# A change to a kernel

A Trainium2 kernel in raw Bass. Each change is traced through the code before it is run; then its result is given, and at the end why.

## The inputs

From the reference program:

~~~python
kernel_name = 'mk_gnn_preln_d2_gnn_r8_460af6'
~~~

The reference program's inputs, by name, type and shape:

~~~text
x: float32 [1250, 512]
src: int32 [21250]
dst: int32 [21250]
node_vec1: float32 [1250, 1]
L0_gnn_f_w1: float32 [64, 16]
L0_gnn_f_b1: float32 [16]
L0_gnn_f_w2: float32 [16, 16]
L0_gnn_f_b2: float32 [16]
L0_gnn_s1_w: float32 [4, 16, 512]
L0_gnn_s1_b: float32 [4, 512]
L0_gnn_b1_w: float32 [4, 16, 512]
L0_gnn_b1_b: float32 [4, 512]
L0_gnn_wq: float32 [4, 512, 512]
L0_gnn_bq: float32 [4, 512]
L0_gnn_wk: float32 [4, 512, 512]
L0_gnn_bk: float32 [4, 512]
L0_gnn_wv: float32 [4, 512, 512]
L0_gnn_bv: float32 [4, 512]
L0_gnn_wo: float32 [4, 512, 512]
L0_gnn_bo: float32 [4, 512]
L0_gnn_s2_w: float32 [4, 16, 512]
L0_gnn_s2_b: float32 [4, 512]
L0_gnn_b2_w: float32 [4, 16, 512]
L0_gnn_b2_b: float32 [4, 512]
L0_gnn_m_w1: float32 [4, 512, 512]
L0_gnn_m_b1: float32 [4, 512]
L0_gnn_m_w2: float32 [4, 512, 512]
L0_gnn_m_b2: float32 [4, 512]
L1_gnn_W1: float32 [512, 512]
L1_gnn_b1: float32 [512]
L1_gnn_W2: float32 [512, 512]
L1_gnn_b2: float32 [512]
~~~

## The kernel

This version passes the check below. Parts that the changes do not touch are left out, as marked.

~~~python
from contextlib import ExitStack
import concourse.bass as bass
from concourse import mybir
ALU = mybir.AluOpType
ACT = mybir.ActivationFunctionType
F32 = mybir.dt.float32
F32R = mybir.dt.float32r
F16 = mybir.dt.float16
BF16 = mybir.dt.bfloat16
I32 = mybir.dt.int32
AX_X = mybir.AxisListType.X
N = 1250
D = 512
E = 21250
L = 4
H = 4
# ... lines 17 to 19 left out
T = 125
NT = N // T
W = 2 * T
NC = NT // 2
KD = D // 128
# ... lines 25 to 28 left out
UNITS = 2 * H
EPS = 1e-5
SCALE = DH ** -0.5
BIG = 1e38
FLOOR = 1e30
MAGIC = 1.5 * 2.0 ** 23
# ... lines 35 to 41 stand in the diff
    counts_dram = nc.dram_tensor("counts_scratch", [N, N], F32, kind="Internal").ap()
    q_dram = nc.dram_tensor("q_scratch", [NC, 128, KD * W], F32, kind="Internal").ap()
    bias_dram = nc.dram_tensor("edge_bias_scratch", [N, N], F32, kind="Internal").ap()
    with ExitStack() as ctx:
        at = [(nc.sbuf_base + 31) // 32 * 32]
        def place(name, shape, dt, where):
            return nc.alloc_sbuf_tensor_at(name, shape, dt, offset=where)
        def region(nbytes):
            start = at[0]
            at[0] += (nbytes + 31) // 32 * 32
            assert at[0] <= nc.sbuf_usable_end, at[0]
            return start
        def sb(name, shape, dt=F32):
            n = 1
            for k in shape[1:]:
                n *= k
            return place(name, shape, dt, region(n * (2 if dt in (F16, BF16) else 4)))
        def sem(name):
            return ctx.enter_context(nc.semaphore(name))
        z = sb("z", [T, NT, D])
        r_kv = region(2 * 4 * KD * N + 2 * 4 * NT * D)
        kT = place("kT", [128, 2, KD, N], F32R, r_kv)
        V = place("V", [T, 2, NT, D], F32R, r_kv + 2 * 4 * KD * N)
        pbuf = sb("pbuf", [T, 2 * N])
# ... lines 66 to 89 stand in the diff
        ident = sb("ident", [128, 128])
        cols = sb("cols", [128, 3 * L * KD + KD])
        eps = sb("eps", [T, 1])
        stats = sb("stats", [T, 2, 6])
        mv = sb("mv", [T, 2, 2])
        lnv = sb("lnv", [T, 2])
        r0 = sb("r0", [T, 2])
        nt_a = sb("nt_a", [T, 2])
        nt_b = sb("nt_b", [T, 2])
        nt_c = sb("nt_c", [T, 2])
        rstd = sb("rstd", [T, 2])
        ztmp = sb("ztmp", [T, 2, D])
        nmx = sb("nmx", [T, 2])
        den = sb("den", [T, 2])
        dmx = sb("dmx", [T, 2])
        rden = sb("rden", [T, 2])
# ... lines 106 to 110 left out
        def packer(start, end):
            cur = [start]
            def pack(name, shape, dt=F32):
# ... lines 114 to 119 left out
                return place(name, shape, dt, here)
            return pack
        kv_end = r_kv + 2 * 4 * (KD * N + NT * D)
        late = packer(r_kv, kv_end)
        counts = late("counts", [T, NT, N])
# ... lines 125 to 131 stand in the diff
        early = packer(r_kv, kv_end)
        early2 = packer(r_bt, r_bt + 2 * 4 * N)
        embT = early2("embT", [2 * NFREQ, N])
        h1T = early("h1T", [C, N])
        oh_src = early("oh_src", [T, QUAD, N], BF16)
        oh_dst = early("oh_dst", [T, QUAD, T + 1], BF16)
        iota16 = early("iota16", [T, N], F16)
        iota_i = early("iota_i", [T, N], I32)
        zeros16 = early("zeros16", [T, D], BF16)
# ... lines 141 to 143 left out
        nb = early("nb", [2 * NFREQ, N])
        ph = early("ph", [2 * NFREQ, N])
# ... lines 146 to 151 left out
        ct = pbuf[:, 0:N]
# ... lines 153 to 168 left out
        ps = ctx.enter_context(nc.psum_tensor("ps", [128, 8, 512], F32))
        psf = ps[:, :, :].rearrange("p b n -> p (b n)")
        ps_S = psf[0:T, 0:N]
        ps_sb = ps[0:T, 0:4, :].rearrange("p (u a) n -> p u a n", u=2)
        ps_T = ps[:, 3:6, :]
        ps_yT = ps[:, 4:6, :]
        ps_q = ps[:, 6:8, :]
        s = {}
        for name in ("x_ld edge_ld small_ld brow_ld ident consts edge_f edge_t edgeT brow_t cols emb_u emb_r emb_f emb emb_h "
                     "h1 cond_mm condT rm rel cand cand_t red red_t tab prefix tabi onehot oh_used ct_mm ct ct_deg ct_t ct_e "
# ... lines 179 to 185 stand in the diff
        block = ctx.enter_context(nc.Block())
        def rows(ap2):
            return ((0, LOW_ROWS), (LOW_ROWS, T))
        def settled(eng):
            eng.sem_inc(s["settled"], 1)
        @block.sync
        def _(sp):
# ... lines 193 to 196 left out
            sp.dma_start(nb[:, :], node_vec1.rearrange("n a -> a n").to_broadcast([2 * NFREQ, N])).then_inc(s["small_ld"], 16)
# ... lines 198 to 201 left out
            for i, b in enumerate((bq, bk, m_b1)):
                sp.dma_start(brow[i * L * KD:(i + 1) * L * KD, :], b.rearrange("l (k p) -> (l k) p", p=128)).then_inc(s["brow_ld"], 16)
            sp.dma_start(brow[3 * L * KD:3 * L * KD + KD, :], g_b1.rearrange("(k p) -> k p", p=128)).then_inc(s["brow_ld"], 16)
            for t in range(NT):
                sp.dma_start(z[:, t, :], x[t * T:(t + 1) * T, :]).then_inc(s["x_ld"], 16)
            def load_w(slot, w, name):
                sp.dma_start(slot, w.rearrange("(k p) n -> p k n", p=128)).then_inc(s[name], 16)
            def lay(w, l):
# ... lines 210 to 219 stand in the diff
                    sp.dma_start(lnw[q:q + C, 0, :], lay(sw, l)).then_inc(s["ldLN"], 16)
                    sp.dma_start(lnw[q + C:q + C + 1, 0, :], row(sbias, l)).then_inc(s["ldLN"], 16)
                    sp.dma_start(lnw[q:q + C, 1, :], lay(bw, l)).then_inc(s["ldLN"], 16)
                    sp.dma_start(lnw[q + C:q + C + 1, 1, :], row(bbias, l)).then_inc(s["ldLN"], 16)
            def load_o(l):
# ... lines 225 to 232 stand in the diff
                    start = g * W + u * T + a
                    view = bias_dram[bass.ds(start, b - a), :] if not isinstance(g, int) else bias_dram[start:start + b - a, :]
                    sp.dma_start(bt[a:b, u, :], view).then_inc(s[f"st{u}"], 16)
# ... lines 236 to 244 stand in the diff
            with sp.Fori(0, NT) as t:
                sp.wait_ge(s["bdone"], t + 1)
# ... lines 247 to 258 stand in the diff
                sp.wait_ge(s["lnS"], 2 * l + 1)
                settled(sp)
                load_ln(l, s2_w, s2_b, b2_w, b2_b)
                with sp.Fori(0, NC - 1) as g:
                    G = l * NC + g
                    sp.wait_ge(s["qg"], AHEAD + H * (G + 1))
                    sp.dma_start(qc_flat, q_view(g + 1)).then_inc(s["q_ld"], 16)
                    for u in range(2):
                        sp.wait_ge(s["ttr"], AHEAD + (UNITS * G + UNITS - 1 + u))
                        load_bias(g + 1, u)
                sp.wait_ge(s["lnS"], 2 * l + 2)
# ... lines 270 to 289 stand in the diff
                    load_o(l + 1)
# ... lines 291 to 296 stand in the diff
            for c in range(NC):
                if c:
                    sp.wait_ge(s["g_xz"], c)
# ... lines 300 to 306 left out
        def _(pool):
            g = nc.gpsimd
            for name in AHEAD_OF:
# ... lines 310 to 314 left out
            g.iota(iota_i[:, :], pattern=[[1, N]], base=0, channel_multiplier=0).then_inc(s["consts"], 1)
# ... lines 316 to 336 left out
            g.memset(lnw[:, :, :], 0.0).then_inc(s["consts"], 1)
            pool.wait_ge(s["consts"], 12)
            g.memset(condS[:, :].bitcast(F32), 0.0).then_inc(s["consts"], 1)
# ... lines 340 to 345 stand in the diff
                g.tensor_scalar(blk_max[:, :, :], cblk[:, :, :], 1.0, None, ALU.max).then_inc(s["bmax"], 1)
                pool.wait_ge(s["bst_out"], AHEAD + t * 16)
                settled(pool)
# ... lines 349 to 352 left out
            def split_ln(i):
                pool.wait_ge(s["ldLN"], 192 * (i + 1))
                pool.wait_ge(s["sb"], AHEAD + NC * i)
                settled(pool)
                g.tensor_copy(lnS[:, :, :], lnw[:, :, :]).then_inc(s["lnhi"], 1)
                pool.wait_ge(s["lnhi"], i + 1)
                settled(pool)
                q = slice(32, 32 + C + 1)
                g.tensor_tensor(lnS[q, :, :], lnw[q, :, :], lnS[q, :, :].bitcast(F32), ALU.subtract).then_inc(s["lnS"], 1)
                pool.wait_ge(s["lnS"], i + 1)
                settled(pool)
            def cond_chunk(f, c):
                pool.wait_ge(s["sb"], AHEAD + f)
                settled(pool)
                g.tensor_copy(condc[:, :], condS[:, bass.ds(c * W, W)].bitcast(F32)).then_inc(s["condc"], 1)
            def q_head(G, h):
                pool.wait_ge(s["q_ld"], 16 * (G + 1))
                settled(pool)
                g.tensor_copy(qg[:, 0, h, :], qc[:, h, :]).then_inc(s["qgh"], 1)
                pool.wait_ge(s["qgh"], H * G + h + 1)
                settled(pool)
                g.tensor_tensor(qg[:, 1, h, :], qc[:, h, :], qg[:, 0, h, :].bitcast(F32), ALU.subtract).then_inc(s["qg"], 1)
# ... lines 375 to 381 stand in the diff
                    g.tensor_copy(vh, ztmp[:, u, :]).then_inc(s["vhi"], 1)
                    pool.wait_ge(s["vhi"], i + 1)
                    g.tensor_tensor(vl, ztmp[:, u, :], vh.bitcast(F32), ALU.subtract).then_inc(s["v_e"], 1)
            pool.wait_ge(s["condS"], 1)
            with pool.Fori(0, L) as l:
                split_ln(2 * l)
                cond_chunk(2 * NC * l, 0)
                with pool.Fori(0, NC - 1) as c:
# ... lines 390 to 395 stand in the diff
                    G = l * NC + g_
                    for h in range(H):
# ... lines 398 to 405 stand in the diff
        def _(act):
            sc = nc.scalar
            act.wait_ge(s["consts"], 14)
            act.wait_ge(s["emb_f"], 1)
            sc.activation(embT[:, :], phr[:, :], ACT.Sin, scale=6.2831850).then_inc(s["emb"], 1)
            act.wait_ge(s["emb_h"], 3)
            act.wait_ge(s["small_ld"], 16 * 5)
            sc.activation(h1T[:, :], psf[0:C, 0:N], ACT.Silu, bias=fb[:, 0:1]).then_inc(s["h1"], 1)
            sc.preload_act_table_set("natural_log_exp_and_others")
            for i, (a, b) in enumerate(COLS):
                act.wait_ge(s["cond_mm"], 3)
                sc.activation(condT[0:C, a:b], psf[0:C, 2048 + a:2048 + b], ACT.Identity, bias=fb[:, 1:2]).then_inc(s["condT"], 1)
            with act.Fori(0, NT) as t:
                act.wait_ge(s["ct_mm"], t + 1)
                act.wait_ge(s["ct_t"], AHEAD + 3 * t)
                act.wait_ge(s["ct_deg"], AHEAD + t)
                sc.activation(ct, ps_S, ACT.Copy).then_inc(s["ct"], 1)
                act.wait_ge(s["cnt_out"], AHEAD + 16 * t)
                for p, (a, b) in enumerate(PIECES):
                    act.wait_ge(s["ct_t"], AHEAD + (t * 3 + p + 1))
                    sc.activation(cblk[:, a:b, :], ps_T[0:T, p, 0:(b - a) * T].rearrange("p (t n) -> p t n", n=T),
                                  ACT.Copy).then_inc(s["ct_e"], 1)
                act.wait_ge(s["bmax"], t + 1)
                sc.activation(blk_ln[:, :, :], blk_max[:, :, :], ACT.Ln).then_inc(s["bln"], 1)
            def rsqrt0(f):
                act.wait_ge(s["stats"], f + 1)
                sc.activation(lnv[:, :], mv[:, :, 1], ACT.Ln, bias=eps[:, :]).then_inc(s["lnv"], 1)
                act.wait_ge(s["lnv"], f + 1)
# ... lines 434 to 457 stand in the diff
                    sc.activation(P[:, u, :], P[:, u, :], ACT.Exp, bias=nmx[:, u:u + 1], scale=-1.0,
                                  accum_out=den[:, u:u + 1]).then_inc(s["exp"], 1)
            def turn_out(U, h, u):
                for i, (a, b) in enumerate(PIECES):
                    act.wait_ge(s["Tp"], AHEAD + 3 * U + i + 1)
                    sc.activation(PT[:, h % 2, 0, a:b, u * T:(u + 1) * T],
                                  ps_T[0:T, i, 0:(b - a) * T].rearrange("p (t n) -> p t n", n=T), ACT.Copy).then_inc(s["Thi"], 1)
            def attn_out(G, h):
                act.wait_ge(s["PV"], H * G + h + 1)
                sc.activation(outTg[:, h, :], ps_q[:, h % 2, 0:W], ACT.Copy).then_inc(s["oT"], 1)
            def attn_group(G, last):
                for k in range(UNITS):
                    h, u = k // 2, k % 2
                    turn_out(UNITS * G + k, h, u)
# ... lines 472 to 478 left out
            F0 = NC
            with act.Fori(0, L) as l:
                f = 2 * NC * l
                rsqrt0(F0 + f)
                with act.Fori(0, NC - 1) as c:
                    yT_out(f + c)
                    rsqrt0(F0 + f + c + 1)
# ... lines 486 to 490 left out
                exp_unit(UNITS * NC * l, 0)
                exp_unit(UNITS * NC * l + 1, 1)
                with act.Fori(0, NC - 1) as g_:
                    attn_group(l * NC + g_, False)
# ... lines 495 to 500 stand in the diff
                    h_out(l, c)
                yT_out(f2 + NC - 1)
                h_out(l, NC - 1)
            fg = 2 * NC * L
            act.wait_ge(s["g_dg"], 1)
            sc.activation(dis_a[:, :], dis_b[:, :], ACT.Ln).then_inc(s["g_dg"], 1)
            act.wait_ge(s["g_dg"], 2)
            sc.activation(dis0[:, :], dis_a[:, :], ACT.Exp, scale=-0.5).then_inc(s["g_dg"], 1)
            for c in range(NC):
                rsqrt0(F0 + fg + c)
                yT_out(fg + c)
            for j in range(KD):
                act.wait_ge(s["g_agd"], j + 1)
                sc.activation(aggT[:, j, :], aggT[:, j, :], ACT.Relu,
                              bias=cols[:, 3 * L * KD + j:3 * L * KD + j + 1]).then_inc(s["g_agT"], 1)
        @block.vector
        def _(dve):
# ... lines 518 to 532 left out
            v.tensor_tensor(phr[:, :], ph[:, :], phr[:, :], ALU.subtract).then_inc(s["emb_f"], 1)
# ... lines 534 to 559 left out
            v.tensor_copy(cols[:, L * KD:], ps[:, 6, L * KD:3 * L * KD + KD]).then_inc(s["cols"], 1)
# ... lines 561 to 587 left out
            v.tensor_tensor(condS[64:64 + C + 1, :], condT[:, :], condS[0:C + 1, :].bitcast(F32), ALU.subtract).then_inc(s["condS"], 1)
            with dve.Fori(0, NT) as t:
# ... lines 590 to 601 left out
                dve.wait_ge(s["ct"], AHEAD + (t + 1))
                v.tensor_reduce(deg[:, bass.ds(t, 1)], ct, AX_X, ALU.add).then_inc(s["ct_deg"], 1)
# ... lines 604 to 615 left out
            def front_norm(f, c):
                dve.wait_ge(s["r0"], f + 1)
                dve.wait_ge(s["stats"], f + 1)
                v.scalar_tensor_tensor(out=nt_a[:, :], in0=mv[:, :, 1], scalar=EPS, in1=r0[:, :], op0=ALU.add,
                                       op1=ALU.mult).then_inc(s["nw"], 1)
                dve.wait_ge(s["nw"], 4 * f + 1)
                v.tensor_tensor(nt_b[:, :], nt_a[:, :], r0[:, :], ALU.mult).then_inc(s["nw"], 1)
                dve.wait_ge(s["nw"], 4 * f + 2)
                v.tensor_scalar(nt_c[:, :], nt_b[:, :], -0.5, 1.5, ALU.mult, ALU.add).then_inc(s["nw"], 1)
                dve.wait_ge(s["nw"], 4 * f + 3)
                v.tensor_tensor(rstd[:, :], nt_c[:, :], r0[:, :], ALU.mult).then_inc(s["nw"], 1)
                dve.wait_ge(s["nw"], 4 * f + 4)
                for u in range(2):
                    e = v.tensor_scalar(xn[:, u, :], tile_of(c, u), mv[:, u, 0:1], rstd[:, u:u + 1], ALU.subtract, ALU.mult)
                e.then_inc(s["xn"], 1)
            def front_mod(f):
                dve.wait_ge(s["sb"], AHEAD + f + 1)
                dve.wait_ge(s["xn"], F0 + f + 1)
                dve.wait_ge(s["yTp"], AHEAD + f)
# ... lines 635 to 642 left out
            F0 = NC
            dve.wait_ge(s["x_ld"], 16 * NT)
            dve.wait_ge(s["ct_t"], AHEAD + 3 * NT)
            for c in range(NC):
                front_stats(c, c)
# ... lines 648 to 656 stand in the diff
                                           op1=ALU.subtract).then_inc(s["k_e"], 1)
            def v_out(l, c):
                dve.wait_ge(s["ldA"], 64 * (l + 1))
                dve.wait_ge(s["v_mm"], l * NC + c + 1)
                dve.wait_ge(s["v_e"], AHEAD + 2 * (l * NC + c))
                for u in range(2):
                    v.tensor_tensor(ztmp[:, u, :], ps_q[0:T, u, :], bvb[:, :], ALU.add).then_inc(s["vt"], 1)
            def score_max(G, U, u, first):
                dve.wait_ge(s["S"], U + 1)
                dve.wait_ge(s[f"st{u}"], 32 * (G + 1))
                if not first:
                    dve.wait_ge(s["Tp"], AHEAD + (3 * (U - 1)))
                settled(dve)
                v.tensor_tensor_reduce(out=P[:, u, :], in0=ps_S, in1=bt[:, u, :], scale=-1.0, scalar=FLOOR,
                                       op0=ALU.add, op1=ALU.min, accum_out=nmx[:, u:u + 1]).then_inc(s["ttr"], 1)
            def normalise(U, u):
                dve.wait_ge(s["exp"], U + 1)
                v.tensor_scalar(dmx[:, u:u + 1], den[:, u:u + 1], 1e-30, None, ALU.max).then_inc(s["dmx"], 1)
                dve.wait_ge(s["dmx"], U + 1)
                v.reciprocal(rden[:, u:u + 1], dmx[:, u:u + 1]).then_inc(s["rden"], 1)
                dve.wait_ge(s["rden"], U + 1)
                v.tensor_scalar(P[:, u, :], P[:, u, :], rden[:, u:u + 1], None, ALU.mult).then_inc(s["P"], 1)
            def turn_low(U, h, u):
                for i, (a, b) in enumerate(PIECES):
                    dve.wait_ge(s["Thi"], 3 * U + i + 1)
                    o = PT[:, h % 2, :, a:b, u * T:(u + 1) * T]
                    v.tensor_tensor(o[:, 1], ps_T[0:T, i, 0:(b - a) * T].rearrange("p (t n) -> p t n", n=T),
                                    o[:, 0].bitcast(F32), ALU.subtract).then_inc(s["Te"], 1)
            def attn_add(l, g_):
                dve.wait_ge(s["ldO"], 32 * (l + 1))
                G = l * NC + g_
                for u in range(2):
                    dve.wait_ge(s["wo_mm"], 2 * G + u + 1)
                    v.tensor_tensor(ztmp[:, u, :], ps_q[0:T, u, :], bob[:, :], ALU.add).then_inc(s["zt"], 1)
                for u in range(2):
                    dve.wait_ge(s["zt"], 2 * G + u + 1)
                    v.tensor_tensor(tile_of(g_, u), tile_of(g_, u), ztmp[:, u, :], ALU.add).then_inc(s["zB"], 1)
            def mlp_add(l, c):
                dve.wait_ge(s["ldM"], 48 * (l + 1))
                a = l * NC + c
                for u in range(2):
                    dve.wait_ge(s["o_mm"], 2 * a + u + 1)
                    v.tensor_tensor(ztmp[:, u, :], ps_q[0:T, u, :], b2b[:, :], ALU.add).then_inc(s["zct"], 1)
                for u in range(2):
                    dve.wait_ge(s["zct"], 2 * a + u + 1)
                    v.tensor_tensor(tile_of(c, u), tile_of(c, u), ztmp[:, u, :], ALU.add).then_inc(s["zC"], 1)
            def attn_chunk(l, g_, last):
                G = l * NC + g_
                for k in range(UNITS):
                    n = k + 2
                    if n < UNITS or not last:
                        score_max(G + n // UNITS, UNITS * G + n, n % 2, False)
                    turn_low(UNITS * G + k, k // 2, k % 2)
                    if n < UNITS or not last:
                        normalise(UNITS * G + n, n % 2)
                attn_add(l, g_)
            dve.wait_ge(s["z0"], NC)
            with dve.Fori(0, L) as l:
                f = 2 * NC * l
                dve.wait_ge(s["zC"], AHEAD + f)
                front_stats(F0 + f, 0)
# ... lines 718 to 728 stand in the diff
                    score_max(l * NC, UNITS * NC * l + u, u, True)
                    normalise(UNITS * NC * l + u, u)
                with dve.Fori(0, NC - 1) as g_:
                    attn_chunk(l, g_, False)
                attn_chunk(l, NC - 1, True)
                dve.wait_ge(s["zB"], AHEAD + f + 2 * NC)
                dve.wait_ge(s["Tp"], AHEAD + 3 * UNITS * NC * (l + 1))
                f2 = 2 * NC * l + NC
# ... lines 737 to 747 stand in the diff
            v.tensor_tensor(dis_a[:, :], dis_b[:, :], dis0[:, :], ALU.mult).then_inc(s["g_dg"], 1)
            dve.wait_ge(s["g_dg"], 4)
            v.tensor_tensor(dis_a[:, :], dis_a[:, :], dis0[:, :], ALU.mult).then_inc(s["g_dg"], 1)
            dve.wait_ge(s["g_dg"], 5)
            v.tensor_scalar(dis_b[:, :], dis_a[:, :], -0.5, 1.5, ALU.mult, ALU.add).then_inc(s["g_dg"], 1)
            dve.wait_ge(s["g_dg"], 6)
            v.tensor_tensor(dis[:, :], dis_b[:, :], dis0[:, :], ALU.mult).then_inc(s["g_dg"], 1)
            dve.wait_ge(s["g_dg"], 7)
            for t in range(NT):
                e = v.tensor_scalar(diags[:, t * T:(t + 1) * T], ident[0:T, 0:T], dis[:, t:t + 1], None, ALU.mult)
            e.then_inc(s["g_diag"], 1)
            dve.wait_ge(s["g_cnt"], 16 * NT)
            for t in range(NT):
                e = v.tensor_tensor(counts[:, t, t * T:(t + 1) * T], counts[:, t, t * T:(t + 1) * T], ident[0:T, 0:T], ALU.add)
            e.then_inc(s["g_A"], 1)
            fg = 2 * NC * L
            dve.wait_ge(s["zC"], AHEAD + fg)
            for c in range(NC):
                dve.wait_ge(s["g_x"], 32 * (c + 1))
                v.tensor_tensor(z[:, 2 * c:2 * c + 2, :], z[:, 2 * c:2 * c + 2, :], xs[:, :, :], ALU.add).then_inc(s["g_xz"], 1)
                dve.wait_ge(s["g_xz"], c + 1)
                front_stats(F0 + fg + c, c)
                front_norm(F0 + fg + c, c)
# ... lines 771 to 776 stand in the diff
                                    ALU.mult).then_inc(s["g_hs"], 1)
            dve.wait_ge(s["g_bc"], 1)
            v.tensor_copy(disb[:, :], psf[:, 0:N]).then_inc(s["g_disb"], 1)
            dve.wait_ge(s["g_disb"], 1)
            for j in range(KD):
                dve.wait_ge(s["g_ag"], j + 1)
                o = 1536 * (j % 2)
                v.tensor_tensor(aggT[:, j, :], psf[:, o:o + N], disb[:, :], ALU.mult).then_inc(s["g_agd"], 1)
            for t in range(NT):
                dve.wait_ge(s["g_hs_mm"], NT + t + 1)
                v.tensor_scalar(hs[:, t, :], ps_q[0:T, t % 2, :], dis[:, t:t + 1], None, ALU.mult).then_inc(s["g_hs"], 1)
# ... lines 788 to 794 left out
        def _(pe):
            mm = nc.tensor.matmul
# ... lines 797 to 814 left out
            for a, b in COLS:
                mm(psf[0:C, a:b], fw1[:, :], embT[:, a:b], start=True, stop=True).then_inc(s["emb_h"], 1)
            pe.wait_ge(s["h1"], 1)
            pe.wait_ge(s["cols"], 1)
            pe.wait_ge(s["tabi"], 1)
            pe.wait_ge(s["edgeT"], 1)
            for a, b in COLS:
                mm(psf[0:C, 2048 + a:2048 + b], fw2[:, :], h1T[:, a:b], start=True, stop=True).then_inc(s["cond_mm"], 1)
            pe.wait_ge(s["consts"], 14)
            pe.wait_ge(s["condT"], 3)
            mm(ps[0:T, 7, :], zeros16[:, 0:T], zeros16[:, :], start=True, stop=True).then_inc(s["oh_used"], QUAD)
            with pe.Fori(0, NT) as t:
                quads = pe.value_load(tab[0:1, bass.ds(t + NT, 1)], min_val=1, max_val=EC // QUAD + 1)
                before = pe.value_load(tab[0:1, bass.ds(t + 2 * NT, 1)], min_val=0, max_val=(EC // QUAD + 1) * NT)
                pe.wait_ge(s["ct"], AHEAD + t)
# ... lines 830 to 842 left out
                pe.wait_ge(s["ct"], AHEAD + t + 1)
                pe.wait_ge(s["ct_e"], AHEAD + 3 * t)
                for p, (a, b) in enumerate(PIECES):
                    for m in range(a, b):
                        e = turn(ps_T[0:T, p, (m - a) * T:(m - a + 1) * T], ct[:, m * T:(m + 1) * T], ident[0:T, 0:T])
                    e.then_inc(s["ct_t"], 1)
            def product(out_, lhs, rhs, start, stop):
                for i, (a, b) in enumerate(((0, 0), (0, 1), (1, 0))):
                    e = mm(out_, lhs(a), rhs(b), start=start and i == 0, stop=stop and i == 2)
                return e
            def scale_bias(f, i):
# ... lines 854 to 856 left out
                for u in range(2):
                    for a in range(2):
                        e = mm(ps_sb[:, u, a, :], condc[:, u * T:(u + 1) * T], lnS[:, a, :], start=True, stop=True)
                e.then_inc(s["sb"], 1)
            def turn_y(f, k_e=None):
                pe.wait_ge(s["y"], AHEAD + f + 1)
                pe.wait_ge(s["yT"], AHEAD + f)
                if k_e is not None:
                    pe.wait_ge(s["k_e"], AHEAD + k_e)
                for k in range(KD):
                    for u in range(2):
# ... lines 868 to 909 stand in the diff
                pe.wait_ge(s["qg"], AHEAD + (H * G + h + 1))
                pe.wait_ge(s["ttr"], AHEAD + U)
                for a, b in COLS:
                    e = product(psf[0:T, a:b], lambda i: qg[:, i, h, u * T:(u + 1) * T], lambda i: kT[:, i, h, a:b], True, True)
                e.then_inc(s["S"], 1)
            def turn_probs(U, u):
                pe.wait_ge(s["P"], U + 1)
                pe.wait_ge(s["Te"], AHEAD + 3 * U)
                for p, (a, b) in enumerate(PIECES):
                    for m in range(a, b):
                        e = turn(ps_T[0:T, p, (m - a) * T:(m - a + 1) * T], P[:, u, m * T:(m + 1) * T], ident[0:T, 0:T])
                    e.then_inc(s["Tp"], 1)
            def attend(G, h, part):
                ms = (range(0, NT // 2), range(NT // 2, NT), range(NT))[part]
                if part != 1:
                    pe.wait_ge(s["Te"], AHEAD + 3 * UNITS * G + 3 * (2 * h + 2))
                    if h < 2:
                        pe.wait_ge(s["zB"], AHEAD + 2 * G)
                    else:
                        pe.wait_ge(s["oT"], H * G + h - 1)
                for m in ms:
                    e = product(ps_q[:, h % 2, 0:W], lambda i: V[:, i, m, h * DH:(h + 1) * DH], lambda i: PT[:, h % 2, i, m, :],
                                m == 0, m == NT - 1)
                if part != 0:
                    e.then_inc(s["PV"], 1)
            def attn_group(l, g_, last):
                G = l * NC + g_
                for k in range(UNITS):
                    n = k + 2
                    if n < UNITS or not last:
                        scores(G + n // UNITS, UNITS * G + n, n % UNITS // 2, n % 2)
                    turn_probs(UNITS * G + k, k % 2)
                    if k >= 2:
                        attend(G, k // 2 - 1, k % 2)
                attend(G, H - 1, 2)
# ... lines 945 to 951 stand in the diff
                pe.wait_ge(s["zC"], AHEAD + 2 * NC * l)
                settled(pe)
                turn_y(2 * NC * l)
                with pe.Fori(0, NC - 1) as c:
                    project(l, c, True)
                project(l, NC - 1, False)
                pe.wait_ge(s["k_e"], AHEAD + KD * NC * (l + 1))
                pe.wait_ge(s["v_e"], AHEAD + 2 * NC * (l + 1))
                for u in range(2):
                    scores(l * NC, UNITS * NC * l + u, 0, u)
                with pe.Fori(0, NC - 1) as g_:
                    attn_group(l, g_, False)
                attn_group(l, NC - 1, True)
                pe.wait_ge(s["ttr"], AHEAD + UNITS * NC * (l + 1))
                pe.wait_ge(s["Te"], AHEAD + 3 * UNITS * NC * (l + 1))
                scale_bias(2 * NC * l + NC, 2 * l + 1)
                turn_y(2 * NC * l + NC)
                pe.wait_ge(s["zB"], AHEAD + 2 * NC * (l + 1))
                settled(pe)
                with pe.Fori(0, NC - 1) as c:
# ... lines 972 to 985 stand in the diff
                e = mm(psf[:, a:b], ones[:, :], diags[:, a:b], start=True, stop=True)
            e.then_inc(s["g_bc"], 1)
# ... lines 988 to 990 left out
            for j in range(KD):
# ... lines 992 to 994 left out
                for a, b in COLS:
                    for m in range(NT):
                        e = mm(psf[:, o + a:o + b], hs[:, m, j * 128:(j + 1) * 128], counts[:, m, a:b],
# ... lines 998 to 1008 stand in the diff
                if t >= 2:
                    pe.wait_ge(s["g_fin"], t - 1)
                for m in range(NT):
                    e = mm(ps[0:T, t % 2, :], counts[:, m, t * T:(t + 1) * T], hs[:, m, :], start=(m == 0), stop=(m == NT - 1))
                e.then_inc(s["g_ft"], 1)
_P = "L0_gnn_"
_INS = ["x", "src", "dst", "node_vec1"] + [_P + n for n in (
    "f_w1 f_b1 f_w2 f_b2 s1_w s1_b b1_w b1_b wq bq wk bk wv bv wo bo s2_w s2_b b2_w b2_b m_w1 m_b1 m_w2 m_b2").split()] + [
# ... lines 1017 to 1032 left out
~~~

## The check

Each version is built for the chip and then run in the instruction-level simulator with its race detector on. The run must end, and the outputs must be finite and agree with the reference within bounds. A version can fail by a data race, a semaphore race, a deadlock, NaN or inf, wrong values, a read of memory that it has not written, or a refusal by the build. The simulator fills memory that was never written with NaN and refuses most reads of bytes that still belong to an earlier tile. The race detector takes semaphore waits and drains, with what follows from them, as order. Queue order serves between TensorE's matmuls and transposes, except in the row-tile case below; on another engine it does not order a compute instruction's write after an earlier compute instruction's read, whatever the distance. It also counts as data races, when nothing orders them, two engines on one PSUM bank and 32-partition quadrant, reads included; two matmuls from different row tiles of one tiling mode into one bank and quadrant; and two Pool instructions in which different Q7 cores both read or both write the same 16 partitions, the cores being counted from each operand's start partition. A wait on an engine's compute instruction covers its earlier compute instructions. Most reads of SBUF or PSUM bytes last written under another tensor's name are refused, padding included.

## Change 1, to the kernel above

~~~diff
--- before.py
+++ after.py
@@ -35,7 +35,7 @@
 COLS = [(0, 512), (512, 1024), (1024, N)]
 PIECES = [(0, 4), (4, 8), (8, NT)]
 AHEAD = 1
-AHEAD_OF = "sb y yT yTp zC v_e ct ct_t ct_deg ct_e bst_out ttr Te zB k_e Tp cnt_out q_st qg".split()
+AHEAD_OF = "sb y yT yTp zC v_e ct ct_t ct_deg ct_e bst_out ttr Te zB k_e Tp cnt_out q_st qg wa vt".split()
 LOW_ROWS = 112
 def build(nc, x, src, dst, node_vec1, f_w1, f_b1, f_w2, f_b2, s1_w, s1_b, b1_w, b1_b, wq, bq, wk, bk, wv, bv,
           wo, bo, s2_w, s2_b, b2_w, b2_b, m_w1, m_b1, m_w2, m_b2, g_W1, g_b1, g_W2, g_b2, out):
@@ -66,24 +66,27 @@
         P = pbuf[:, :].rearrange("p (b n) -> p b n", b=2)
         xn = pbuf[:, 0:2 * D].rearrange("p (u d) -> p u d", u=2)
         y = pbuf[:, 2 * D:4 * D].rearrange("p (u d) -> p u d", u=2)
-        r_pt = region(2 * 2 * 4 * NT * W)
+        r_pt = region(2 * 2 * 4 * NT * W + 2 * 4 * N)
         PT = place("PT", [T, 2, 2, NT, W], F32R, r_pt)
-        wa = place("wa", [128, 3, KD, D], F32, r_pt)
-        WQ, WK, WV = (wa[:, i] for i in range(3))
-        r_bt = region(2 * 4 * N)
+        wa = place("wa", [128, 3, 2, KD, D], F32R, r_pt)
+        WV, WK, WQ = (wa[:, i] for i in range(3))
+        r_bt = r_pt + 2 * 2 * 4 * NT * W
         bt = place("bt", [T, 2, N], F32, r_bt)
-        wm = sb("wm", [128, 3, KD, D])
-        WO, M1, M2 = (wm[:, i] for i in range(3))
+        r_wm = region(4 * 3 * KD * D)
+        wm = place("wm", [128, 3, KD, D], F32, r_wm)
+        WO = wm[:, 0]
+        wa_raw = place("wa_raw", [128, 3, KD, D], F32, r_kv)
+        wmS = place("wmS", [128, 2, 2, KD, D], F32R, r_kv + 4 * 3 * KD * D)
+        hT = place("hT", [128, 2, KD, W], F32R, r_kv + 4 * 7 * KD * D)
         lnw = sb("lnw", [KC, 2, D])
         lnS = sb("lnS", [KC, 2, D], F32R)
         bvb = sb("bvb", [T, D])
         bob = sb("bob", [T, D])
         b2b = sb("b2b", [T, D])
         outTg = sb("outTg", [128, KD, W])
-        yTc = outTg
         r_qg = region(2 * 4 * KD * W)
         qg = place("qg", [128, 2, KD, W], F32R, r_qg)
-        hTc = place("hTc", [128, KD, W], F32, r_qg)
+        yT = place("yT", [128, 2, KD, W], F32R, r_qg)
         qc = sb("qc", [128, KD, W])
         condS = sb("condS", [KC, N], F32R)
         condc = sb("condc", [KC, W], F32R)
@@ -125,7 +128,8 @@
         disb = late("disb", [128, N])
         aggT = late("aggT", [128, KD, N])
         ones = late("ones", [T, 128])
-        hs = place("hs", [T, NT, D], F32, r_pt + 2 * 4 * KD * D)
+        hs = place("hs", [T, NT, D], F32, r_wm)
+        W2 = place("W2", [128, KD, D], F32, r_pt)
         late2 = packer(r_bt, r_bt + 2 * 4 * N)
         diags = late2("diags", [T, N])
         xs = late2("xs", [T, 2, D])
@@ -179,7 +183,7 @@
                      "bmax bln bmask bdone bst_out cnt_out condS0 condS lnhi lnS onesr "
                      "bn stats lnv r0 nw xn sb ysc y yTp yT condc condc_used "
                      "ldA ldLN ldO ldM q_mm q_e k_mm k_e v_mm v_e "
-                     "S ttr exp dmx rden P Tp Te PV oT wo_mm zt zB st0 st1 qg qgh q_st q_ld khi vt vhi Thi "
+                     "S ttr exp dmx rden P Tp Te PV oT wo_mm zt zB st0 st1 qg qgh q_st q_ld khi vt vhi Thi wa_hi wa wm_hi wmS yThi hhi hraw ldG "
                      "h_mm h_e o_mm zct zC "
                      "g_cnt g_x g_xz g_A g_dg g_diag g_bc g_disb g_hs_mm g_hs g_ag g_agd g_agT g_ft g_fin g_fz g_out z0 settled").split():
             s[name] = sem(name)
@@ -210,10 +214,10 @@
                 return w[bass.ds(l, 1)].rearrange("a k n -> (a k) n") if not isinstance(l, int) else w[l]
             def row(b, l):
                 return b[bass.ds(l, 1), :] if not isinstance(l, int) else b[l:l + 1, :]
-            def load_attn(l):
-                load_w(WQ, lay(wq, l), "ldA")
-                load_w(WK, lay(wk, l), "ldA")
-                load_w(WV, lay(wv, l), "ldA")
+            def load_attn(l, to):
+                load_w(to[:, 0], lay(wv, l), "ldA")
+                load_w(to[:, 1], lay(wk, l), "ldA")
+                load_w(to[:, 2], lay(wq, l), "ldA")
                 sp.dma_start(bvb[:, :], row(bv, l).to_broadcast([T, D])).then_inc(s["ldA"], 16)
             def load_ln(l, sw, sbias, bw, bbias):
                 for q in (0, 32, 64):
@@ -225,8 +229,8 @@
                 load_w(WO, lay(wo, l), "ldO")
                 sp.dma_start(bob[:, :], row(bo, l).to_broadcast([T, D])).then_inc(s["ldO"], 16)
             def load_m(l):
-                load_w(M1, lay(m_w1, l), "ldM")
-                load_w(M2, lay(m_w2, l), "ldM")
+                load_w(wm[:, 1], lay(m_w1, l), "ldM")
+                load_w(wm[:, 2], lay(m_w2, l), "ldM")
                 sp.dma_start(b2b[:, :], row(m_b2, l).to_broadcast([T, D])).then_inc(s["ldM"], 16)
             def load_bias(g, u):
                 for a, b in ((0, LOW_ROWS), (LOW_ROWS, T)):
@@ -236,9 +240,10 @@
             def q_view(c):
                 return q_dram[c] if isinstance(c, int) else q_dram[bass.ds(c, 1)].rearrange("a p n -> (a p) n")
             qc_flat = qc[:, :, :].rearrange("p k n -> p (k n)")
-            load_attn(0)
+            load_attn(0, wm)
             sp.wait_ge(s["consts"], 14)
             load_ln(0, s1_w, s1_b, b1_w, b1_b)
+            sp.wait_ge(s["wa"], AHEAD + 3)
             load_o(0)
             load_m(0)
             by_tile = [d.rearrange("(a p) m -> p a m", p=T) for d in (counts_dram, bias_dram)]
@@ -247,12 +252,14 @@
                 for d, blk, name in zip(by_tile, (cblk, blk_bias), ("cnt_out", "bst_out")):
                     sp.dma_start(d[:, :, bass.ds(t * T, T)], blk[:, :, :]).then_inc(s[name], 16)
             sp.wait_ge(s["bst_out"], AHEAD + 16 * NT)
-            load_bias(0, 0)
-            load_bias(0, 1)
             def layer(l, last):
                 with sp.Fori(0, NC) as c:
                     sp.wait_ge(s["q_e"], KD * (l * NC + c + 1))
                     sp.dma_start(q_view(c), qc_flat).then_inc(s["q_st"], 16)
+                sp.wait_ge(s["q_mm"], KD * NC * (l + 1))
+                settled(sp)
+                for u in range(2):
+                    load_bias(0, u)
                 sp.wait_ge(s["q_st"], AHEAD + 16 * NC * (l + 1))
                 settled(sp)
                 sp.dma_start(qc_flat, q_view(0)).then_inc(s["q_ld"], 16)
@@ -270,20 +277,14 @@
                 settled(sp)
                 if not last:
                     load_ln(l + 1, s1_w, s1_b, b1_w, b1_b)
-                    for u in range(2):
-                        sp.wait_ge(s["ttr"], AHEAD + (UNITS * NC * (l + 1) - 1 + u))
-                        load_bias(0, u)
                 sp.wait_ge(s["PV"], H * NC * (l + 1))
                 settled(sp)
                 if not last:
-                    load_attn(l + 1)
+                    load_attn(l + 1, wa_raw)
                 else:
-                    load_w(WQ, g_W1, "ldA")
-                    load_w(WK, g_W2, "ldA")
+                    for i in range(3):
+                        load_w(wa_raw[:, i], g_W1, "ldA")
                     sp.dma_start(bvb[:, :], g_b2.rearrange("(a n) -> a n", a=1).to_broadcast([T, D])).then_inc(s["ldA"], 16)
-                    sp.wait_ge(s["cnt_out"], AHEAD + 16 * NT)
-                    for t in range(NT):
-                        sp.dma_start(counts[:, t, :], counts_dram[t * T:(t + 1) * T, :]).then_inc(s["g_cnt"], 16)
                 sp.wait_ge(s["zB"], AHEAD + (2 * NC * (l + 1)))
                 settled(sp)
                 if not last:
@@ -291,6 +292,12 @@
                 sp.wait_ge(s["zC"], AHEAD + (2 * NC * (l + 1)))
                 if not last:
                     load_m(l + 1)
+                else:
+                    sp.wait_ge(s["wa"], AHEAD + 3 * (L + 1))
+                    load_w(W2[:, :, :], g_W2, "ldG")
+                    sp.wait_ge(s["cnt_out"], AHEAD + 16 * NT)
+                    for t in range(NT):
+                        sp.dma_start(counts[:, t, :], counts_dram[t * T:(t + 1) * T, :]).then_inc(s["g_cnt"], 16)
             with sp.Fori(0, L - 1) as l:
                 layer(l, False)
             layer(L - 1, True)
@@ -340,6 +347,18 @@
             pool.wait_ge(s["consts"], 13)
             g.memset(lnS[:, :, :].bitcast(F32), 0.0).then_inc(s["consts"], 1)
             pool.wait_ge(s["consts"], 14)
+            def split_wa(raw, l, i):
+                n = 3 * l + i
+                pool.wait_ge(s["ldA"], 64 * (l + 1))
+                settled(pool)
+                g.tensor_copy(wa[:, i, 0], raw[:, i]).then_inc(s["wa_hi"], 1)
+                pool.wait_ge(s["wa_hi"], n + 1)
+                settled(pool)
+                g.tensor_tensor(wa[:, i, 1], raw[:, i], wa[:, i, 0].bitcast(F32), ALU.subtract).then_inc(s["wa"], 1)
+            pool.wait_ge(s["emb_h"], len(COLS))
+            settled(pool)
+            for i in range(3):
+                split_wa(wm, 0, i)
             with pool.Fori(0, NT) as t:
                 pool.wait_ge(s["ct_e"], AHEAD + 3 * (t + 1))
                 settled(pool)
@@ -375,7 +394,7 @@
             def v_split(l, c):
                 for u in range(2):
                     i = 2 * (l * NC + c) + u
-                    pool.wait_ge(s["vt"], i + 1)
+                    pool.wait_ge(s["vt"], AHEAD + i + 1)
                     settled(pool)
                     vh = V[:, 0, bass.ds(2 * c + u, 1), :].rearrange("p a d -> p (a d)")
                     vl = V[:, 1, bass.ds(2 * c + u, 1), :].rearrange("p a d -> p (a d)")
@@ -390,6 +409,8 @@
                     cond_chunk(2 * NC * l + c + 1, c + 1)
                     v_split(l, c)
                 v_split(l, NC - 1)
+                pool.wait_ge(s["v_mm"], NC * (l + 1))
+                settled(pool)
                 for h in range(H):
                     q_head(l * NC, h)
                 with pool.Fori(0, NC - 1) as g_:
@@ -398,8 +419,10 @@
                         pool.wait_ge(s["S"], UNITS * G + 2 * h + 2)
                         q_head(G + 1, h)
                 split_ln(2 * l + 1)
-                with pool.Fori(0, NC) as c:
+                for c in range(NC):
                     cond_chunk(2 * NC * l + NC + c, c)
+                    if c >= 2:
+                        split_wa(wa_raw, l + 1, c - 2)
             pool.wait_ge(s["zC"], AHEAD + 2 * NC * L)
             g.memset(ones[:, :], 1.0).then_inc(s["onesr"], 1)
         @block.scalar
@@ -434,24 +457,30 @@
                 sc.activation(r0[:, :], lnv[:, :], ACT.Exp, scale=-0.5).then_inc(s["r0"], 1)
             def yT_out(f):
                 act.wait_ge(s["yTp"], AHEAD + f + 1)
-                sc.activation(yTc[:, :, :].rearrange("p (a k) n -> p a (k n)", a=2), ps_yT[:, :, 0:2 * W], ACT.Copy).then_inc(s["yT"], 1)
+                sc.activation(yT[:, 0].rearrange("p (a k) n -> p a (k n)", a=2), ps_yT[:, :, 0:2 * W], ACT.Copy).then_inc(s["yThi"], 1)
             def q_out(l, c):
-                act.wait_ge(s["q_mm"], l * NC + c + 1)
                 act.wait_ge(s["q_st"], AHEAD + 16 * (l * NC + c))
                 act.wait_ge(s["qg"], AHEAD + H * NC * l)
                 for j in range(KD):
+                    act.wait_ge(s["q_mm"], KD * (l * NC + c) + j + 1)
                     sc.activation(qc[:, j, :], ps_q[:, j // 2, (j % 2) * W:(j % 2 + 1) * W], ACT.Identity,
                                   bias=cols[:, bass.ds(l * KD + j, 1)], scale=SCALE).then_inc(s["q_e"], 1)
             def k_out(l, c):
-                act.wait_ge(s["k_mm"], l * NC + c + 1)
                 for j in range(KD):
+                    act.wait_ge(s["k_mm"], KD * (l * NC + c) + j + 1)
                     sc.activation(kT[:, 0, j, bass.ds(c * W, W)], ps_yT[:, j // 2, (j % 2) * W:(j % 2 + 1) * W], ACT.Identity,
                                   bias=cols[:, bass.ds(l * KD + (L * KD + j), 1)]).then_inc(s["khi"], 1)
             def h_out(l, c):
-                act.wait_ge(s["h_mm"], l * NC + c + 1)
                 for j in range(KD):
-                    sc.activation(hTc[:, j, :], ps_q[:, j // 2, (j % 2) * W:(j % 2 + 1) * W], ACT.Relu,
-                                  bias=cols[:, bass.ds(2 * L * KD + l * KD + j, 1)]).then_inc(s["h_e"], 1)
+                    act.wait_ge(s["h_mm"], KD * (l * NC + c) + j + 1)
+                    for o, name in ((hT[:, 0, j, :], "hhi"), (qc[:, j, :], "hraw")):
+                        sc.activation(o, ps_q[:, j // 2, (j % 2) * W:(j % 2 + 1) * W], ACT.Relu,
+                                      bias=cols[:, bass.ds(2 * L * KD + l * KD + j, 1)]).then_inc(s[name], 1)
+            def split_m(l):
+                act.wait_ge(s["ldM"], 48 * (l + 1))
+                act.wait_ge(s["PV"], H * NC * (l + 1))
+                for i in range(2):
+                    sc.activation(wmS[:, i, 0], wm[:, 1 + i], ACT.Copy).then_inc(s["wm_hi"], 1)
             def exp_unit(U, u):
                 act.wait_ge(s["ttr"], AHEAD + U + 1)
                 if u is not None:
@@ -495,6 +524,7 @@
                 attn_group(l * NC + NC - 1, True)
                 f2 = 2 * NC * l + NC
                 rsqrt0(F0 + f2)
+                split_m(l)
                 with act.Fori(0, NC - 1) as c:
                     yT_out(f2 + c)
                     rsqrt0(F0 + f2 + c + 1)
@@ -648,9 +678,20 @@
                 front_norm(c, c)
                 dve.wait_ge(s["xn"], c + 1)
                 v.tensor_scalar(z[:, 2 * c:2 * c + 2, :], xn, 0.0, None, ALU.max).then_inc(s["z0"], 1)
+            def yT_low(f):
+                dve.wait_ge(s["yThi"], f + 1)
+                v.tensor_tensor(yT[:, 1].rearrange("p (a k) n -> p a (k n)", a=2), ps_yT[:, :, 0:2 * W],
+                                yT[:, 0].bitcast(F32).rearrange("p (a k) n -> p a (k n)", a=2), ALU.subtract).then_inc(s["yT"], 1)
+            def h_low(l, c):
+                for j in range(KD):
+                    dve.wait_ge(s["hraw"], KD * (l * NC + c) + j + 1)
+                    v.tensor_tensor(hT[:, 1, j, :], qc[:, j, :], hT[:, 0, j, :].bitcast(F32), ALU.subtract).then_inc(s["h_e"], 1)
+            def split_m(l, i):
+                dve.wait_ge(s["wm_hi"], 2 * l + i + 1)
+                v.tensor_tensor(wmS[:, i, 1], wm[:, 1 + i], wmS[:, i, 0].bitcast(F32), ALU.subtract).then_inc(s["wmS"], 1)
             def k_out(l, c):
-                dve.wait_ge(s["khi"], KD * (l * NC + c + 1))
                 for j in range(KD):
+                    dve.wait_ge(s["khi"], KD * (l * NC + c) + j + 1)
                     v.scalar_tensor_tensor(out=kT[:, 1, j, bass.ds(c * W, W)], in0=ps_yT[:, j // 2, (j % 2) * W:(j % 2 + 1) * W],
                                            scalar=cols[:, bass.ds(l * KD + (L * KD + j), 1)],
                                            in1=kT[:, 0, j, bass.ds(c * W, W)].bitcast(F32), op0=ALU.add,
@@ -718,11 +759,13 @@
                 front_norm(F0 + f, 0)
                 front_mod(f)
                 with dve.Fori(0, NC - 1) as c:
+                    yT_low(f + c)
                     front_stats(F0 + f + c + 1, c + 1)
+                    front_norm(F0 + f + c + 1, c + 1)
                     k_out(l, c)
-                    front_norm(F0 + f + c + 1, c + 1)
                     front_mod(f + c + 1)
                     v_out(l, c)
+                yT_low(f + NC - 1)
                 k_out(l, NC - 1)
                 v_out(l, NC - 1)
                 for u in range(2):
@@ -737,11 +780,17 @@
                 front_stats(F0 + f2, 0)
                 front_norm(F0 + f2, 0)
                 front_mod(f2)
+                split_m(l, 0)
+                split_m(l, 1)
                 with dve.Fori(0, NC - 1) as c:
+                    yT_low(f2 + c)
                     front_stats(F0 + f2 + c + 1, c + 1)
                     front_norm(F0 + f2 + c + 1, c + 1)
+                    h_low(l, c)
                     front_mod(f2 + c + 1)
                     mlp_add(l, c)
+                yT_low(f2 + NC - 1)
+                h_low(l, NC - 1)
                 mlp_add(l, NC - 1)
             v.tensor_scalar(dis_b[:, :], deg[:, :], 1.0, None, ALU.add).then_inc(s["g_dg"], 1)
             dve.wait_ge(s["g_dg"], 3)
@@ -771,6 +820,7 @@
                 dve.wait_ge(s["xn"], F0 + fg + c + 1)
                 dve.wait_ge(s["yTp"], AHEAD + fg + c)
                 v.tensor_scalar(y, xn, 0.0, None, ALU.max).then_inc(s["y"], 1)
+                yT_low(fg + c)
                 for u in range(2):
                     dve.wait_ge(s["g_hs_mm"], 2 * c + u + 1)
                     v.tensor_scalar(hs[:, 2 * c + u, :], ps_q[0:T, u, :], dis[:, 2 * c + u:2 * c + u + 1], None,
@@ -868,42 +918,44 @@
                         o = (k % 2) * W + u * T
                         e = turn(ps_yT[:, k // 2, o:o + T], y[:, u, k * 128:(k + 1) * 128], ident[0:T, 0:T])
                 e.then_inc(s["yTp"], 1)
-            def features(out_banks, w, rhs):
+            def features(out_banks, w, rhs, name):
                 for j in range(KD):
                     for k in range(KD):
-                        e = mm(out_banks[:, j // 2, (j % 2) * W:(j % 2 + 1) * W], w[:, k, j * 128:(j + 1) * 128], rhs[:, k, :],
-                               start=(k == 0), stop=(k == KD - 1))
-                return e
+                        e = product(out_banks[:, j // 2, (j % 2) * W:(j % 2 + 1) * W], lambda i: w[:, i, k, j * 128:(j + 1) * 128],
+                                    lambda i: rhs[:, i, k, :], k == 0, k == KD - 1)
+                    e.then_inc(s[name], 1)
             def nodes(u, lhs, w):
                 for k in range(KD):
-                    e = mm(ps_q[0:T, u, :], lhs[:, k, u * T:(u + 1) * T], w[:, k, :], start=(k == 0), stop=(k == KD - 1))
+                    e = product(ps_q[0:T, u, :], lambda i: lhs[:, i, k, u * T:(u + 1) * T], lambda i: w[:, i, k, :],
+                                k == 0, k == KD - 1)
                 return e
             def project(l, c, more):
                 a, f = l * NC + c, 2 * NC * l + c
                 pe.wait_ge(s["yT"], AHEAD + f + 1)
-                pe.wait_ge(s["ldA"], 64 * (l + 1))
-                pe.wait_ge(s["v_e"], AHEAD + 2 * a)
-                features(ps_q, WQ, yTc).then_inc(s["q_mm"], 1)
-                features(ps_yT, WK, yTc).then_inc(s["k_mm"], 1)
+                pe.wait_ge(s["wa"], AHEAD + 3 * (l + 1))
+                pe.wait_ge(s["vt"], AHEAD + 2 * a)
+                features(ps_q, WQ, yT, "q_mm")
+                features(ps_yT, WK, yT, "k_mm")
                 if more:
                     scale_bias(f + 1, 2 * l)
                 pe.wait_ge(s["q_e"], KD * (a + 1))
                 for u in range(2):
-                    e = nodes(u, yTc, WV)
+                    e = nodes(u, yT, WV)
                 e.then_inc(s["v_mm"], 1)
                 if more:
                     turn_y(f + 1, KD * (a + 1))
             def mlp(l, c, more):
                 a, f = l * NC + c, 2 * NC * l + NC + c
                 pe.wait_ge(s["yT"], AHEAD + f + 1)
-                pe.wait_ge(s["ldM"], 48 * (l + 1))
+                pe.wait_ge(s["wmS"], 2 * l + 1)
                 pe.wait_ge(s["zC"], AHEAD + 2 * a)
-                features(ps_q, M1, yTc).then_inc(s["h_mm"], 1)
+                features(ps_q, wmS[:, 0], yT, "h_mm")
                 if more:
                     scale_bias(f + 1, 2 * l + 1)
                 pe.wait_ge(s["h_e"], KD * (a + 1))
-                for u in range(2):
-                    nodes(u, hTc, M2).then_inc(s["o_mm"], 1)
+                pe.wait_ge(s["wmS"], 2 * l + 2)
+                for u in range(2):
+                    nodes(u, hT, wmS[:, 1]).then_inc(s["o_mm"], 1)
                 if more:
                     turn_y(f + 1)
             def scores(G, U, h, u):
@@ -945,7 +997,9 @@
                 pe.wait_ge(s["oT"], H * (G + 1))
                 pe.wait_ge(s["ldO"], 32 * (l + 1))
                 for u in range(2):
-                    nodes(u, outTg, WO).then_inc(s["wo_mm"], 1)
+                    for k in range(KD):
+                        e = mm(ps_q[0:T, u, :], outTg[:, k, u * T:(u + 1) * T], WO[:, k, :], start=(k == 0), stop=(k == KD - 1))
+                    e.then_inc(s["wo_mm"], 1)
             pe.wait_ge(s["ct_e"], AHEAD + 3 * NT)
             with pe.Fori(0, L) as l:
                 scale_bias(2 * NC * l, 2 * l)
@@ -972,14 +1026,14 @@
                     mlp(l, c, True)
                 mlp(l, NC - 1, False)
             fg = 2 * NC * L
-            pe.wait_ge(s["ldA"], 64 * L + 48)
+            pe.wait_ge(s["wa"], AHEAD + 3 * (L + 1))
             pe.wait_ge(s["zC"], AHEAD + 2 * NC * L)
             for c in range(NC):
                 turn_y(fg + c)
                 pe.wait_ge(s["yT"], AHEAD + fg + c + 1)
                 pe.wait_ge(s["g_hs"], 2 * c)
                 for u in range(2):
-                    nodes(u, yTc, WQ).then_inc(s["g_hs_mm"], 1)
+                    nodes(u, yT, WQ).then_inc(s["g_hs_mm"], 1)
             pe.wait_ge(s["g_diag"], 1)
             pe.wait_ge(s["onesr"], 1)
             for a, b in COLS:
@@ -998,11 +1052,12 @@
                                start=(m == 0), stop=(m == NT - 1))
                 e.then_inc(s["g_ag"], 1)
             pe.wait_ge(s["g_agT"], KD)
+            pe.wait_ge(s["ldG"], 16)
             for t in range(NT):
                 if t >= 2:
                     pe.wait_ge(s["g_hs"], NT + t - 1)
                 for k in range(KD):
-                    e = mm(ps_q[0:T, t % 2, :], aggT[:, k, t * T:(t + 1) * T], WK[:, k, :], start=(k == 0), stop=(k == KD - 1))
+                    e = mm(ps_q[0:T, t % 2, :], aggT[:, k, t * T:(t + 1) * T], W2[:, k, :], start=(k == 0), stop=(k == KD - 1))
                 e.then_inc(s["g_hs_mm"], 1)
             pe.wait_ge(s["g_hs"], 2 * NT)
             for t in range(NT):
~~~

### Trace

1. The hunks in order.
   - `AHEAD_OF` gains `wa` and `vt`.
   - Buffers: `r_pt` grows to 50000 bytes with `bt` inside it. `wa` is split hi/lo in F32R, with WV, WK, WQ at indices 0, 1, 2. `wm` is placed by offset, `wa_raw`, `wmS` and `hT` are new in `r_kv`, and `yT` takes `r_qg`.
   - Late buffers: `hs` moves to `r_wm`, `W2` goes to `r_pt`.
   - New semaphores: wa_hi, wa, wm_hi, wmS, yThi, hhi, hraw, ldG.
   - SP: `load_attn(l, to)`, a wait on `wa` before `load_o(0)`, `load_bias(0, u)` after `q_mm`, the last layer's loads, and `counts` loaded later.
   - Pool: `split_wa`, the `vt` wait with AHEAD, a `v_mm` wait before `q_head`, and the unrolled MLP loop.
   - ACT: `yT_out`, `q_out`, `k_out`, `h_out` with a wait per j, and `split_m`.
   - DVE: `yT_low`, `h_low`, `split_m`, `k_out` with a wait per j, and reordered calls.
   - PE: `features` increments once per j, `nodes` uses three products, `project` and `mlp` take new waits, `WO` is inlined, and `W2` is used at the end.

2. Sizes. PT takes 2·2·10·250·4 = 40000 bytes. `wa` takes 3·2·4·512·4 = 49152, inside 50000. WV is at 0..16384, WK at 16384..32768, WQ at 32768..49152, so `bt` at 40000..50000 lies over WQ. In `r_kv` (80960 bytes), `wa_raw` is 0..24576, `wmS` 24576..57344, and `hT` 57344..65344. These three are disjoint. The 5000-byte rows of `bt` end at 50000. The layout fits.

3. Does the first `wa` fill deadlock? `load_attn(0, wm)` gives ldA = 4·16 = 64, and `split_wa(wm, 0, i)` waits for 64·1. It also waits for `emb_h` 3, which three matmuls give, and `embT` in `r_bt` is read by those same matmuls. SP's `wait_ge(s["wa"], AHEAD + 3)` needs 4 = 1 + 3. Nothing printed on the path to `emb_h` waits for `ldO` or `ldM`. This closes.

4. Does `bt` overwrite WQ too early? SP waits for `q_mm` >= KD·NC·(l+1), which is 20 for l = 0. `features` gives 4 per chunk over 5 chunks, so 20 marks the last read of WQ. It closes there.

5. Is `vt` balanced? PE waits for `AHEAD + 2 * a`: 1 at a = 0, 9 at a = 4. DVE gives 2 per chunk on top of 1. Pool waits for `AHEAD + i + 1`, which is 2 for the first. Since `ps_q` is last read by the `vt` instructions, PE may overwrite it. This closes.

6. `yT` against `qg`. Pool's `q_head(l * NC, h)` follows `wait_ge(s["v_mm"], NC * (l + 1))`, after the last `yT` read on PE. DVE's own read of `yT[:, 0]` is before its `yT` increment, which PE waited for. ACT's next write of `yT[:, 0]` waits for `yTp`, which follows the matmuls on the previous chunk. This closes.

7. Is the finer wait in `q_out` safe in PSUM? `features(ps_q, WQ, yT, "q_mm")` writes j into `out_banks[:, j // 2, (j % 2) * W:...]` and increments after each j. With W = 250, j = 0 is bank 6 columns 0..249 and j = 1 is bank 6 columns 250..499. ACT now runs `act.wait_ge(s["q_mm"], KD * (l * NC + c) + j + 1)`. For l = 0, c = 0, j = 0 that is q_mm >= 1.
   - After q_mm = 1, PE goes straight on to the 12 matmuls of j = 1 in bank 6, with no wait between.
   - ACT reads bank 6, all 128 partitions, for j = 0. Its other waits are `q_st` >= 1 and `qg` >= 1, both met by the AHEAD increment.
   - No wait orders that read against the j = 1 matmuls. The columns are disjoint, but the Trainium skill's PSUM page guards by bank × quadrant, not by address, and says disjoint columns of one bank still collide. The check counts this as a data race.
   - The old code waited for one increment after all four j, and so had no overlap.

8. The same pattern in the middle and at the end. At c = 2, j = 2, ACT waits for q_mm >= 11 and reads bank 7 while PE writes j = 3 into bank 7. At j = 3 alone PE has left the bank. `k_out` repeats it on banks 4 and 5. DVE's `k_out` now waits for `khi` ... `+ j + 1`, so DVE reads bank 4 at j = 0 while ACT may read it at j = 1. Two readers on one bank also count. `h_out` repeats the first case with `h_mm`, with two ACT reads per j.

9. `hT` and `qc` in the MLP. ACT writes `hT[:, 0, j]` and `qc[:, j]` after `h_mm`, which in PE order follows `nodes` of the previous chunk. DVE's `h_low` of that chunk came before `h_e`, for which PE waited. The SBUF side closes, `wmS` included, since `split_m` waits for `PV` at the last value.

10. `wa` for the next layer. `split_wa(wa_raw, l + 1, c - 2)` runs at c = 2, 3, 4, and waits for ldA >= 64·(l+2). That load follows `PV`, which follows the last `Te`, and so the last read of `bt` and PT. The last layer also loads three weights and one bias, 64 in all. This closes.

11. Does the final phase keep WQ intact? `diags` is first in `late2`, at r_pt + 40000, 5000 bytes; `xs` follows. WQ hi is 32768..40960 and lo is 40960..49152. DVE writes `diags`, and SP fills `xs` for its residual loop, before or during the chunk loop in which PE runs `nodes(u, yT, WQ)`. The printed DVE order has `g_diag` before the `front_norm` calls of that loop. So g_W1's split is overwritten before it is read. This is a second fault, far later in the run.

12. Ranking. Step 7 comes first: in layer 0, chunk 0, ACT's read of bank 6 and PE's j = 1 matmuls have no order on any schedule. Step 11 follows only after four layers. No deadlock or build refusal showed up earlier. The forecast is a data race by PSUM bank conflict between PE and ACT in `q_out`.

Verdict before the run: it fails with a data race (chance of passing: 3 in 100).

### Result

The version failed with a data race.

~~~text
PsumBankConflict: PSUM bank conflict (core 0): Activation READ(ps) and the earlier PE WRITE(ps) both use PSUM bank 6, partitions 0-31, and nothing orders them: the earlier instruction is PE instruction #811 and engine Activation is only synchronized with PE instructions through #799.
Prior Instruction I-3609 :  PE Matmult out=[dt.float32@ps_set+3322:[[4096, 128], [1, 250]]] in=[dt.float32r@yT_67_set+750:[[2000, 128], [1, 250]], dt.float32r@wa_54_set+11904:[[12288, 128], [1, 128]]] start_tensor_calc=False stop_tensor_calc=True tile_size=(128, 128) tile_position=(0, 0)  update:S[q_mm]++1
Current Instruction I-1077 : ACT Activation out=[dt.float32@qc_68_set:[[1000, 128], [1, 250]]] in=[dt.float32@ps_set+3072:[[4096, 128], [1, 250]], dt.float32@cols_72_set:R[Activation_tmp_1075][[52, 128], [1, 1]], 0.08838834764831845, 0] func=ActivationFunctionType.Identity  update:S[q_e]++1
~~~

## Trying a fix

Step 7 found this: ACT I-1077 reads bank 6 at offset 3072 while PE #811 writes it at 3322; ACT is synchronised only through #799. Step 8's places need the same whole-bank waits. For step 11, `WK` also holds g_W1, and `diags` must wait for `wa`.

~~~diff
--- before.py
+++ after.py
@@ -463,15 +463,15 @@
                 act.wait_ge(s["qg"], AHEAD + H * NC * l)
                 for j in range(KD):
-                    act.wait_ge(s["q_mm"], KD * (l * NC + c) + j + 1)
+                    act.wait_ge(s["q_mm"], KD * (l * NC + c) + (j - j % 2 + 2))
                     sc.activation(qc[:, j, :], ps_q[:, j // 2, (j % 2) * W:(j % 2 + 1) * W], ACT.Identity,
                                   bias=cols[:, bass.ds(l * KD + j, 1)], scale=SCALE).then_inc(s["q_e"], 1)
             def k_out(l, c):
                 for j in range(KD):
-                    act.wait_ge(s["k_mm"], KD * (l * NC + c) + j + 1)
+                    act.wait_ge(s["k_mm"], KD * (l * NC + c) + (j - j % 2 + 2))
                     sc.activation(kT[:, 0, j, bass.ds(c * W, W)], ps_yT[:, j // 2, (j % 2) * W:(j % 2 + 1) * W], ACT.Identity,
                                   bias=cols[:, bass.ds(l * KD + (L * KD + j), 1)]).then_inc(s["khi"], 1)
             def h_out(l, c):
                 for j in range(KD):
-                    act.wait_ge(s["h_mm"], KD * (l * NC + c) + j + 1)
+                    act.wait_ge(s["h_mm"], KD * (l * NC + c) + (j - j % 2 + 2))
                     for o, name in ((hT[:, 0, j, :], "hhi"), (qc[:, j, :], "hraw")):
                         sc.activation(o, ps_q[:, j // 2, (j % 2) * W:(j % 2 + 1) * W], ACT.Relu,
@@ -692,5 +692,5 @@
             def k_out(l, c):
                 for j in range(KD):
-                    dve.wait_ge(s["khi"], KD * (l * NC + c) + j + 1)
+                    dve.wait_ge(s["khi"], KD * (l * NC + c) + (j - j % 2 + 2))
                     v.scalar_tensor_tensor(out=kT[:, 1, j, bass.ds(c * W, W)], in0=ps_yT[:, j // 2, (j % 2) * W:(j % 2 + 1) * W],
                                            scalar=cols[:, bass.ds(l * KD + (L * KD + j), 1)],
@@ -803,4 +803,5 @@
             v.tensor_tensor(dis[:, :], dis_b[:, :], dis0[:, :], ALU.mult).then_inc(s["g_dg"], 1)
             dve.wait_ge(s["g_dg"], 7)
+            dve.wait_ge(s["wa"], AHEAD + 3 * (L + 1))
             for t in range(NT):
                 e = v.tensor_scalar(diags[:, t * T:(t + 1) * T], ident[0:T, 0:T], dis[:, t:t + 1], None, ALU.mult)
@@ -1034,5 +1035,5 @@
                 pe.wait_ge(s["g_hs"], 2 * c)
                 for u in range(2):
-                    nodes(u, yT, WQ).then_inc(s["g_hs_mm"], 1)
+                    nodes(u, yT, WK).then_inc(s["g_hs_mm"], 1)
             pe.wait_ge(s["g_diag"], 1)
             pe.wait_ge(s["onesr"], 1)
~~~

Each reader now waits for counts 2 or 4 of its chunk, so the writer or earlier reader has left that bank. All four increments come without needing these readers, so no deadlock follows. `WK` ends at byte 32768, clear of `W2`, `diags` and `xs`, and the DVE wait orders `diags` after Pool's last split of `WQ`. Left-out lines and the long, so far unreached run could still hide another race. Chance of passing: 77 in 100.

The patched version passed the check.

The pass confirms the patch as a whole in the simulator; it was not run on a chip. The patch cures the fault, since each reader waits for both pieces of its bank. It gives up reading j = 0 while PE forms j = 1, but keeps overlap between banks. Not proven alone are the waits on `k_mm`, `h_mm` and `khi`, `WK` in place of `WQ`, and the DVE wait on `wa`.

## Why change 1 failed

The rule, from the check and the Trainium skill's PSUM page, is that two engines may not use one bank and quadrant unordered, disjoint columns included. Before the change, one `q_mm` increment followed all four j, so ACT began its reads only after PE had left both banks.

A chip could be harmed where the two accesses overlap in time: the skill measured PE writes against ScalarE reads raising `PSUM_COLLISION`, with the colliding reads mostly returning wrong data.

The trace in hindsight. Step 7 decided it. Step 8 is false in "At j = 3 alone PE has left the bank": at j = 1 ACT reads bank 6 after q_mm = 2, when PE has gone on to bank 7. The ACT/DVE pair that step 8 names on bank 4 was not reached in the failing run.

Step 11 named a second fault, which that run did not reach either. The patched version does not have it: PE reads `WK` at 16384..32768, clear of `diags` from 40000, and DVE waits for `wa` before it writes `diags`. The failing run settles only the `q_mm` pair. The path to `emb_h` in step 3 and SP's fill of `xs` in step 11 run partly through left-out lines.

To carry over. When one completion increment for a whole PSUM result is split into one per piece, map each piece to its bank and check that waits order the reader, one way or the other, against every access that the writer or any other engine makes to that bank in the same quadrants.
